# A change to a kernel

A Trainium2 kernel in Tile for eight cores. Each change is traced through the code before it is run; then its result is given, and at the end why.

## The inputs

From the reference program:

~~~python
kernel_name = 'mk_conv_seq_d2_conv_nchw256_r2_6fe9de'
~~~

The reference program's inputs, by name, type and shape, before any split over the cores:

~~~text
x: bfloat16 [8, 128, 32, 32]
L0_conv_norm_w: bfloat16 [128]
L0_conv_norm_b: bfloat16 [128]
L0_conv_wq: bfloat16 [128, 128]
L0_conv_bq: bfloat16 [128]
L0_conv_wk: bfloat16 [128, 128]
L0_conv_bk: bfloat16 [128]
L0_conv_wv: bfloat16 [128, 128]
L0_conv_bv: bfloat16 [128]
L0_conv_wp: bfloat16 [128, 128]
L0_conv_bp: bfloat16 [128]
L1_conv_w1: bfloat16 [49, 32]
L1_conv_b1: bfloat16 [32]
L1_conv_w2: bfloat16 [32, 3]
L1_conv_b2: bfloat16 [3]
L1_conv_wr: bfloat16 [128, 128]
~~~

## The kernel

This version passes the check below.

~~~python
import numpy as np
import ml_dtypes
from concourse import mybir, bass
from concourse.replica_groups import get_cc_xor_peer_info
NP = 35
NQ = 4
ROWS = 126
NB = 11
def input_shard_spec():
    return {"x": (("core_a", "core_b", "hbm"), None, None, None)}
def _spectral():
    p = np.arange(NP)
    n = np.arange(32)
    c0 = 1 / np.sqrt(32 * NP)
    ph = 2 * np.pi * (p[:, None] / NP - n[None, :] / 32)
    interior = c0 * np.cos(ph[..., None] * np.arange(-15, 16)).sum(-1)
    e = ((-1.0) ** n) / np.sqrt(32)
    ac = np.cos(2 * np.pi * 16 * p / NP) / np.sqrt(NP)
    sn = np.sin(2 * np.pi * 16 * p / NP) / np.sqrt(NP)
    at = np.vstack([interior + ac[:, None] * e[None, :], e])
    return at, np.concatenate([sn, [0.0]]), e
def _split(value, n):
    rows = np.zeros((128, n))
    left = np.float32(value)
    for k in range(3):
        rows[k] = np.float32(ml_dtypes.bfloat16(left))
        left = np.float32(left - np.float32(rows[k, 0]))
    return rows
def _consts():
    at, sn, e = _spectral()
    p = np.arange(NP)
    offs = [(i, j) for i in range(-3, 4) for j in range(-3, 4)]
    half = [(i, j) for i, j in offs if i > 0 or (i == 0 and j >= 0)]
    fi = np.array([i for i, _ in half], float)
    fj = np.array([j for _, j in half], float)
    wt = np.array([1.0 if (i, j) == (0, 0) else 2.0 for i, j in half])
    early, mid, fp, fq = {}, {}, {}, {}
    early["ident"] = np.eye(128)
    early["ones"] = np.ones((128, 128))
    early["eps6"] = _split(1e-6, 128)
    early["mean"] = np.full((128, 1), 1 / 128)
    fold = np.zeros((128, 25))
    for k, (i, j) in enumerate(half):
        fold[offs.index((i, j)), k] = 1
        fold[offs.index((-i, -j)), k] = 1
    early["fold"] = fold
    tok = np.arange(1024)
    tn, tm = tok // 32, tok % 32
    ang = 2 * np.pi * (tn[:, None] * fi[None] + tm[:, None] * fj[None]) / 32
    fe = np.concatenate([
        np.cos(ang) / 32, np.sin(ang) / 32,
        at.T[tn, :] * e[tm][:, None],
        at.T[tm, :] * e[tn][:, None],
    ], axis=1)
    mid["fe"] = fe.reshape(8, 128, 122).transpose(1, 0, 2).reshape(128, 8 * 122)
    a144 = np.zeros((128, 144))
    for j in range(4):
        a144[j * 32:(j + 1) * 32, j * 36:(j + 1) * 36] = at.T
    mid["a144"] = a144
    fwd = np.zeros((128, ROWS))
    for j in range(3):
        fwd[j * 33:j * 33 + 32, j * 36:(j + 1) * 36] = at.T
        fwd[j * 33 + 32, j * 36:(j + 1) * 36] = -sn
    mid["fwd"] = fwd
    ext = np.zeros((128, 6, ROWS))
    for k in range(6):
        j, p0 = k // 2, 18 * (k % 2)
        ext[j * 33:j * 33 + 32, k, 108:126] = at.T[:, p0:p0 + 18]
        ext[j * 33 + 32, k, 108:126] = -sn[p0:p0 + 18]
    mid["ext"] = ext.reshape(128, 6 * ROWS)
    mid["snq"] = np.tile(sn[None], (128, 1))
    fx = np.zeros((128, 1024))
    fx[0:36] = at[:, tn] * e[tm][None]
    fx[36:72] = at[:, tm] * e[tn][None]
    s2 = sn[:NP] ** 2
    cko = np.zeros((128, ROWS))
    ck = np.zeros((128, 3, 36))
    for t in range(3):
        a = 2 * np.pi * (fi[:, None] * p[None] + fj[:, None] * t) / NP
        ck[0:25, t, :NP] = np.cos(a)
        ck[25:50, t, :NP] = np.sin(a)
        ck[0:25, t, 35] = np.cos(a) @ s2
        ck[25:50, t, 35] = np.sin(a) @ s2
    cko[:, 0:108] = ck.reshape(128, 108)
    cko[100, 108:126] = 1
    mid["ck"] = cko
    a = 2 * np.pi * fi[:, None] * p[None] / NP
    ck[50:75, 0, :NP] = np.cos(a)
    ck[75:100, 0, :NP] = np.sin(a)
    for h in range(2):
        m = np.zeros((128, ROWS))
        m[:, 108:126] = ck[:, 0, 18 * h:18 * h + 18]
        mid[f"cx{h}"] = m
    total = np.zeros((128, ROWS))
    total[0:25] = wt[:, None]
    total[100:103] = _split(1e-8, ROWS)[0:3]
    mid["total"] = total
    ai = 2 * np.pi * fi[:, None] * p[None] / NP
    aj = 2 * np.pi * fj[:, None] * p[None] / NP
    s35 = sn[:NP][None]
    L = np.zeros((128, 72))
    L[0:25, 0:35], L[25:50, 0:35] = np.cos(ai) * s35, np.sin(ai) * s35
    L[0:25, 36:71], L[25:50, 36:71] = np.cos(aj) * s35, np.sin(aj) * s35
    mid["kl"] = L
    mk = np.zeros((128, 72))
    mk[0:36, 36:72] = 1
    mk[36:72, 0:36] = 1
    mid["mask"] = mk
    rk = np.zeros((128, 86))
    b = 2 * np.pi * fj[:, None] * np.concatenate([3 * np.arange(NB), [33, 34, 35]])[None] / NP
    rk[0:25, 0:14] = wt[:, None] * np.cos(b)
    rk[25:50, 0:14] = -wt[:, None] * np.sin(b)
    rk[50:75, 13] = wt * (np.cos(aj) @ s2 - 1)
    rk[75:100, 13] = -wt * (np.sin(aj) @ s2)
    rk[100, 0:4] = 1
    R = np.zeros((50, 72))
    R[0:25, 0:35], R[25:50, 0:35] = np.cos(ai) * s35, -np.sin(ai) * s35
    R[0:25, 36:71], R[25:50, 36:71] = np.cos(aj) * s35, -np.sin(aj) * s35
    rk[0:50, 14:86] = np.concatenate([wt, wt])[:, None] * R
    mid["rk"] = rk
    ee = np.zeros((108, 12, 32))
    for q in range(36):
        j = q % 3
        ee[j * 36:(j + 1) * 36, q // 3, :] = -sn[q] * np.outer(sn, e)
    ee[72:108, 11, :] += at
    inv = ee[:, :, :, None] * at[35][None, None, None, :]
    for q in range(NP):
        j = q % 3
        inv[j * 36:(j + 1) * 36, q // 3] += at[:, :, None] * at[q][None, None, :]
    inv[107, 11] = 0
    inv = inv.reshape(108, 12, 1024)
    full = np.zeros((ROWS, NB, 1024))
    full[0:108] = inv[:, 0:NB]
    for k in range(4):
        full[108:126, k] = fx[18 * k:18 * k + 18]
    for k in range(6):
        full[108:126, 4 + k] = inv[18 * k:18 * k + 18, 11]
    inv = full.reshape(ROWS, NB, NQ, 1024 // NQ).transpose(0, 2, 1, 3).reshape(ROWS, NB * 1024)
    g8 = np.zeros((128, 128))
    for g in range(16):
        g8[g * 8:(g + 1) * 8, g * 8:(g + 1) * 8] = 1 / 8
    fp["g8"] = g8
    G = np.zeros((128, 3))
    for h in range(4):
        G[h * 25:(h + 1) * 25, 0] = -0.25 * (fi ** 2 + fj ** 2)
        G[h * 25:(h + 1) * 25, 1] = 0.25 * (fj ** 2 - fi ** 2)
        G[h * 25:(h + 1) * 25, 2] = 0.25 * 2 * fi * fj
    fq["g"] = G
    fp["zero1"] = np.zeros((128, 1))
    fq["mhalf"] = np.full((128, 1), -0.5)
    fq["eps8"] = np.full((128, 1), 1e-8)
    fq["tiny"] = np.full((128, 1), 2.0 ** -100)
    return early, mid, inv, fp, fq
def _pack(d, dt):
    off, cols, o = {}, [], 0
    for k, v in d.items():
        off[k] = (o, v.shape[1])
        cols.append(v)
        o += v.shape[1]
    return np.ascontiguousarray(np.concatenate(cols, axis=1).astype(dt)), off
def kernel(tc, ins, outs):
    nc = tc.nc
    bf, f32, i32 = mybir.dt.bfloat16, mybir.dt.float32, mybir.dt.int32
    AF, OP = mybir.ActivationFunctionType, mybir.AluOpType
    AX = mybir.AxisListType.X
    ET = mybir.EngineType
    V, A, P, G = nc.vector, nc.scalar, nc.tensor, nc.gpsimd
    out = outs[0]
    S = 128 ** -0.5
    QW = 1024 // NQ
    early, mid, inv, fp, fq = _consts()
    c1, o1 = _pack(early, ml_dtypes.bfloat16)
    c2, o2 = _pack(mid, ml_dtypes.bfloat16)
    cf, of = _pack(fp, np.float32)
    cg, og = _pack(fq, np.float32)
    d1 = nc.inline_tensor(c1, name="cst1")
    d2 = nc.inline_tensor(c2, name="cst2")
    d3 = nc.inline_tensor(cf, name="cstf")
    d5 = nc.inline_tensor(cg, name="cstg")
    d4 = nc.inline_tensor(np.ascontiguousarray(inv.astype(ml_dtypes.bfloat16)), name="csti")
    with tc.sbuf_pool(name="sb", bufs=1) as sb, tc.psum_pool(name="ps", bufs=1) as ps:
        uid = [0]
        def T(shape, dt=bf, name=None):
            uid[0] += 1
            return sb.tile(shape, dt, name=f"{name or 't'}_{uid[0]}")
        high = [ps.tile([128, 512], f32, name=f"p{k}", offset=2048 * k) for k in range(4, 8)]
        bank = [ps.tile([128, 512], f32, name=f"w{k}", offset=2048 * k)[:] for k in range(4)]
        pair = []
        low = []
        def B(b, c0=0, c1=512):
            if b < 4:
                return bank[b][:, c0:c1]
            return high[b - 4][:, c0:c1]
        def Bb(b, c0=0, c1=1024):
            return B(b, c0 // 2, c1 // 2).bitcast(bf)
        x = T([128, 1024], name="x")
        xsrc = ins["x"][:, :, :, :].rearrange("b c h w -> (b c) (h w)")
        wq, wk, wv, wp, wr = (T([128, 128], name=f"w{i}") for i in range(5))
        t1 = T([128, c1.shape[1]], name="c1")
        tf = T([128, cf.shape[1]], f32, name="cf")
        tg = T([128, cg.shape[1]], f32, name="cg")
        t2 = T([128, c2.shape[1]], name="c2")
        ti = T([ROWS, NB * 1024], name="ci")
        junk = T([128, 512], name="junk")
        ma = T([1, 33], name="ma")
        w2r = T([33, 3], name="w2r")
        w2x = T([33, 4], name="w2x")
        vp = T([128, 8, 129], name="vp")
        w1 = T([49, 32], name="w1")
        kas = T([72, 4, ROWS], name="kas")
        def C(k):
            if k in o1:
                o, w = o1[k]
                return t1[:, o:o + w]
            o, w = o2[k]
            return t2[:, o:o + w]
        def F(k):
            if k in of:
                o, w = of[k]
                return tf[:, o:o + w]
            o, w = og[k]
            return tg[:, o:o + w]
        ident, ones = C("ident"), C("ones")
        def vec(eng, n, dt=bf):
            t = T([128, 1], dt, name=n)
            eng.dma_start(out=t[:], in_=ins[n][:].rearrange("(p o) -> p o", o=1))
            return t
        def warm(n, cols=512, bank=0):
            for _ in range(n):
                P.matmul(B(bank, 0, cols), junk[:, 0:128], junk[:, 0:cols], start=True, stop=True)
        def keep(n):
            for _ in range(n):
                P.matmul(B(3, 256, 512), junk[:, 0:128], junk[:, 0:256], start=False, stop=False, skip_group_check=True)
        order_all = {ET.PE, ET.Activation, ET.DVE, ET.Pool, ET.SP}
        sched = tc.manual_schedule(engines=order_all)
        sched.__enter__()
        zero = T([128, 1], f32, name="zero")
        V.memset(zero[:], 0.0)
        V.memset(junk[:], 0.0)
        A.preload_act_table_set("natural_log_exp_and_others")
        nc.sync.dma_start(out=x[:, 0:512], in_=xsrc[:, 0:512])
        A.dma_start(out=x[:, 512:1024], in_=xsrc[:, 512:1024])
        nc.sync.dma_start(out=wq[:], in_=ins["L0_conv_wq"][:, :])
        A.dma_start(out=tf[:], in_=d3[:, :])
        nc.sync.dma_start(out=t1[:], in_=d1[:, :])
        A.dma_start(out=wk[:], in_=ins["L0_conv_wk"][:, :])
        A.dma_start(out=w2r[0:32, :], in_=ins["L1_conv_w2"][:, :])
        A.dma_start(out=w2r[32:33, :], in_=ins["L1_conv_b2"][:].rearrange("(o p) -> o p", o=1))
        nw = vec(G, "L0_conv_norm_w", f32)
        nb = vec(G, "L0_conv_norm_b")
        bq = vec(G, "L0_conv_bq")
        nc.sync.dma_start(out=wp[:], in_=ins["L0_conv_wp"][:, :])
        nc.sync.dma_start(out=wv[:], in_=ins["L0_conv_wv"][:, :])
        bv = vec(nc.sync, "L0_conv_bv")
        bp = vec(nc.sync, "L0_conv_bp")
        nc.sync.dma_start(out=wr[:], in_=ins["L1_conv_wr"][:, :])
        half = T([128, 1], f32, name="half")
        G.memset(half[:], -0.5)
        G.memset(ma[:, 32:33], 1.0)
        G.memset(vp[:, :, 128:129], 1.0)
        G.dma_start(out=w1[:], in_=ins["L1_conv_w1"][:, :])
        G.dma_start(out=ma[:, 0:32], in_=ins["L1_conv_b1"][:].rearrange("(o p) -> o p", o=1))
        nc.sync.dma_start(out=tg[:], in_=d5[:, :])
        nc.sync.dma_start(out=t2[:], in_=d2[:, :])
        for k in range(NQ):
            nc.sync.dma_start(out=ti[:, NB * QW * k:NB * QW * (k + 1)], in_=d4[:, NB * QW * k:NB * QW * (k + 1)])
        st = T([128, 12], f32, name="st")
        mv = T([128, 3], f32, name="mv")
        for k in range(2):
            V.bn_stats(st[:, 6 * k:6 * k + 6], x[:, 512 * k:512 * k + 512])
        V.bn_aggr(mv[:, 0:2], st[:])
        V.scalar_tensor_tensor(mv[:, 1:2], mv[:, 0:1], mv[:, 0:1], mv[:, 1:2], OP.mult, OP.add)
        V.tensor_scalar_mul(mv[:, 2:3], mv[:, 0:1], -1.0)
        warm(7)
        wg = T([128, 128], name="wg")
        wgn = T([128, 128], name="wgn")
        xT = T([128, 8, 128], name="xT")
        def turn(j0, j1):
            for j in range(j0, j1):
                P.transpose(Bb(6, 128 * j, 128 * j + 128), x[:, 128 * j:128 * j + 128], ident)
        warm(1, bank=2)
        P.matmul(B(7, 1, 2), C("eps6")[0:3, :], ones[0:3, 0:1], start=True, stop=False, skip_group_check=True)
        P.matmul(B(7, 0, 3), F("g8"), mv[:], start=False, stop=True, skip_group_check=True)
        P.matmul(B(1, 0, 128), wq[:], wk[:], start=True, stop=True)
        A.copy(wg[:], B(1, 0, 128))
        A.activation(wgn[:], B(1, 0, 128), AF.Copy, scale=nw[:])
        turn(0, 4)
        wT = T([128, 128], name="wT")
        wpT = wT[:]
        P.transpose(Bb(4, 0, 128), wp[:], ident)
        A.copy(wpT, Bb(4, 0, 128))
        turn(4, 8)
        P.matmul(B(0, 0, 1), wg[:], nb[:], start=True, stop=False)
        P.matmul(B(0, 0, 1), wk[:], bq[:], start=False, stop=False)
        P.matmul(B(4, 256, 384), wv[:], wpT, start=True, stop=True)
        warm(4, 256, bank=2)
        veps = T([128, 1], f32, name="veps")
        V.tensor_scalar(veps[:], B(7, 0, 1), B(7, 2, 3), B(7, 1, 2), OP.mult, OP.add)
        nmean = T([128, 1], name="nmean")
        V.tensor_copy(nmean[:], B(7, 2, 3))
        rstd = T([128, 1], f32, name="rstd")
        G.tensor_tensor(rstd[:], veps[:], half[:], OP.pow)
        G.memset(kas[:], 0.0)
        kern = T([103, 1], name="kern")
        G.memset(kern[:], 1.0)
        G.tensor_copy(w2x[:, 0:3], w2r[:])
        G.tensor_scalar(w2x[:, 3:4], w2r[:, 2:3], -2.0, None, OP.mult)
        wpv = T([128, 128], name="wpv")
        A.copy(wpv[:], B(4, 256, 384))
        wpvn = T([128, 128], name="wpvn")
        A.activation(wpvn[:], B(4, 256, 384), AF.Copy, scale=nw[:])
        wga = T([128, 128], name="wga")
        V.tensor_scalar_mul(wga[:], wgn[:], rstd[:])
        ga = T([128, 1], f32, name="ga")
        V.tensor_mul(ga[:], rstd[:], nw[:])
        wpva = T([128, 128], name="wpva")
        P.matmul(B(0, 0, 1), wga[:], nmean[:], start=False, stop=True)
        P.matmul(B(2, 0, 256), wga[:], x[:, 0:256], start=True, stop=True)
        P.matmul(B(3, 0, 256), wga[:], x[:, 256:512], start=True, stop=True)
        gb = T([128, 1], name="gb")
        V.scalar_tensor_tensor(gb[:], nmean[:], ga[:], nb[:], OP.mult, OP.add)
        apb = T([128, 1], f32, name="apb")
        V.tensor_mul(apb[:], B(0, 0, 1), ga[:])
        V.tensor_scalar_mul(wpva[:], wpvn[:], rstd[:])
        h = T([128, 1024], name="h")
        V.tensor_scalar(h[:, 0:256], B(2, 0, 256), ga[:], apb[:], OP.mult, OP.add)
        A.activation(h[:, 256:512], B(3, 0, 256), AF.Identity, bias=apb[:], scale=ga[:])
        bias_bc = T([128, 128], name="bias")
        for k, (b, w) in enumerate(((gb[:], wpv[:]), (bv[:], wpT), (bp[:], ident))):
            P.matmul(B(7, 128, 256), b.to_broadcast([128, 128]), w, start=(k == 0), stop=(k == 2))
        wrT = T([128, 128], name="wrT")
        w1f = T([25, 32], name="w1f")
        P.matmul(B(7, 384, 416)[0:25, :], C("fold")[0:49, :], w1[:], start=True, stop=True)
        P.transpose(Bb(7, 896, 1024), wr[:], ident)
        V.tensor_copy(bias_bc[:], B(7, 128, 256))
        def project(k):
            for j in range(4):
                P.matmul(B((4, 5)[k], 128 * j, 128 * j + 128), x[:, 128 * (4 * k + j):128 * (4 * k + j) + 128], wpva[:],
                         start=True, stop=True)
            V.tensor_tensor(vp[:, 4 * k:4 * k + 4, 0:128], B((4, 5)[k]).rearrange("p (j c) -> p j c", j=4),
                            bias_bc[:].unsqueeze(1).to_broadcast([128, 4, 128]), OP.add)
        project(0)
        rr = T([128, 8], f32, name="rr")
        s_ = [T([128, 128], name=f"s{i}") for i in range(8)]
        E = [[T([128, 2, 512], name=f"E{ih}_{jp}") for jp in range(4)] for ih in range(2)]
        withx = (True, True, True, True, False, False, True, False)
        fe = C("fe")
        AV = ((4, 0), (4, 1), (4, 2), (5, 0), (6, 0), (6, 1), (5, 1), (4, 0))
        def av_ap(i, n=129):
            b, o = AV[i]
            return B(b, 129 * o, 129 * o + n)
        def scores_first():
            for jj in range(2):
                P.matmul(B(jj), x[:, 128 * jj:128 * jj + 128], h[:, 0:512], start=True, stop=True)
                A.activation(E[0][0][:, jj, :], B(jj), AF.Exp, bias=F("zero1"), scale=S)
        def scores(ih, jp, dg=None):
            for jj in range(2):
                j = 2 * jp + jj
                P.matmul(B(2 * (jp % 2) + jj), x[:, 128 * j:128 * j + 128], h[:, 512 * ih:512 * ih + 512],
                         start=True, stop=(dg is None))
                if dg is not None:
                    P.matmul(B(2 * (jp % 2) + jj), ones, dg[:].rearrange("p t c -> p (t c)"), start=False, stop=True)
            src = pair[jp % 2].rearrange("p (j i) -> p j i", j=2)
            for i0, i1 in ((0, 512),) if (ih, jp) != (1, 3) else ((0, 256), (256, 512)):
                A.activation(E[ih][jp][:, :, i0:i1], src[:, :, i0:i1], AF.Exp, bias=F("zero1"), scale=S)
        def values(ih, jp, ts=(0, 1, 2, 3), js=(0, 1)):
            turns = [(jj, t) for t in ts for jj in js]
            for jj, t in turns:
                i = 4 * ih + t
                first = jp == 0 and jj == 0 and i in (0, 3, 4, 7)
                P.matmul(av_ap(i), E[ih][jp][:, jj, 128 * t:128 * t + 128], vp[:, 2 * jp + jj, :],
                         start=first, stop=(jp == 3 and jj == 1), skip_group_check=True)
        def normalize(tiles):
            for i in tiles:
                if withx[i]:
                    V.scalar_tensor_tensor(s_[i][:], av_ap(i, 128), rr[:, i:i + 1], xT[:, i, :], OP.mult, OP.add)
                else:
                    A.activation(s_[i][:], av_ap(i, 128), AF.Copy, scale=rr[:, i:i + 1])
        def inverse_sums(i0, n):
            b, o = AV[i0]
            V.reciprocal(rr[:, i0:i0 + n], B(b, 129 * o, 129 * (o + n)).rearrange("p (k c) -> p k c", c=129)[:, :, 128])
        def pieces(i):
            return [s_[i][:]] + ([] if withx[i] else [xT[:, i, :]])
        def centre(tiles, last=7):
            for i in tiles:
                P.matmul(B(7, 0, 122), s_[i][:], fe[:, 122 * i:122 * i + 122], start=(i == 0), stop=(i == last))
        def centre_x():
            for k in range(8):
                if not withx[k]:
                    P.matmul(B(7, 0, 122), xT[:, k, :], fe[:, 122 * k:122 * k + 122], start=False, stop=False)
        U = [T([128, 12, 33], name=f"U{k}") for k in range(3)]
        Vt = T([99, 12, 128], name="Vt")
        xe = T([128, 72], name="xe")
        un = T([128, 1], f32, name="un")
        mag = T([128, 25], name="mag")
        sq = T([128, 50], f32, name="sq")
        m2 = T([128, 25], f32, name="m2")
        lm = T([128, 25], f32, name="lm")
        def along_w():
            for i in range(8):
                ap = B(i // 2, (i % 2) * 144, (i % 2) * 144 + 144)
                pc = pieces(i)
                for k, src in enumerate(pc):
                    P.matmul(ap, src, C("a144"), start=(i % 2 == 0 and k == 0), stop=(k == len(pc) - 1), skip_group_check=True)
        def magnitude_a():
            A.activation(sq[:], B(7, 0, 50), AF.Square, bias=F("zero1"))
            V.tensor_add(m2[:], sq[:, 0:25], sq[:, 25:50])
        def magnitude_b():
            V.tensor_copy(xe[:], B(7, 50, 122))
            V.tensor_copy(un[:], B(7, 85, 86))
            A.activation(lm[:], m2[:], AF.Ln, bias=F("tiny"))
            A.activation(mag[:], lm[:], AF.Exp, bias=F("zero1"), scale=0.5)
        scores_first()
        V.tensor_copy(w1f[:], B(7, 384, 416)[0:25, :])
        V.tensor_copy(wrT[:], Bb(7, 896, 1024))
        wrT = wrT[:]
        project(1)
        pair += [ps.tile([128, 1024], f32, name=f"pair{k}", offset=4096 * k)[:] for k in range(2)]
        bank[:] = [pair[k // 2][:, 512 * (k % 2):512 * (k % 2) + 512] for k in range(4)]
        scores(0, 1)
        values(0, 0, (0, 1, 2), (0,))
        scores(0, 2)
        values(0, 0, (0, 1, 2), (1,))
        P.matmul(B(7), wga[:], x[:, 512:1024], start=True, stop=True)
        V.tensor_scalar(h[:, 512:1024], B(7), ga[:], apb[:], OP.mult, OP.add)
        V.tensor_copy(xT[:], Bb(6).rearrange("p (j c) -> p j c", j=8))
        scores(0, 3)
        values(0, 0, (3,))
        values(0, 1)
        scores(1, 0)
        values(0, 2)
        scores(1, 1)
        values(0, 3)
        inverse_sums(0, 3)
        inverse_sums(3, 1)
        normalize((3, 0, 1, 2))
        scores(1, 2)
        values(1, 0, (0, 1))
        scores(1, 3)
        values(1, 0, (2, 3))
        values(1, 1, (0, 1))
        values(1, 2, (0, 1))
        values(1, 1, (2, 3))
        values(1, 3, (0, 1))
        inverse_sums(4, 2)
        normalize((4, 5))
        values(1, 2, (2, 3))
        values(1, 3, (2, 3))
        inverse_sums(6, 1)
        inverse_sums(7, 1)
        normalize((6, 7))
        centre((0, 1, 2, 3))
        centre_x()
        centre((4, 5, 6, 7))
        bad = T([128, 16], name="bad")
        G.tensor_scalar(bad[:, 0:8], rr[:], 1e-30, None, OP.is_lt)
        G.tensor_scalar(bad[:, 8:16], rr[:], 1e30, None, OP.is_gt)
        P.matmul(B(6, 448, 464)[0:1, :], ones[:, 0:1], bad[:], start=True, stop=True)
        flag_t = T([1, 8], i32, name="flag")
        V.tensor_reduce(flag_t[:, 0:1], B(6, 448, 464)[0:1, :], AX, OP.max)
        warm(2, 256, 5)
        magnitude_a()
        low.append(ps.tile([128, 2048], f32, name="low", offset=0))
        pair[:] = [low[0][:, 1024 * k:1024 * k + 1024] for k in range(2)]
        bank[:] = [low[0][:, 512 * k:512 * k + 512] for k in range(4)]
        cen = T([25, 1], name="cen")
        xs = T([72, 128], name="xs")
        hid = T([33, 1], name="hid")
        prv, pra = B(7, 4, 6)[0:100, :], B(5, 256, 258)[0:100, :]
        def u_evac(eng, k):
            src = low[0][:].rearrange("c (b x) -> c b x", b=4)[:, :, 0:288].rearrange("c b (n q) -> c q b n", q=36)[:, 12 * k:12 * k + 12]
            eng(U[k][:, :, 0:32].rearrange("c q (b n) -> c q b n", b=4), src)
        VB, XB, RB = (0, 5, 6), (5, 1, 2), (3, 4)
        def v_mm(k, bs=range(4)):
            for b in bs:
                P.matmul(B(VB[k], 128 * b, 128 * b + 128)[0:99, :], U[k][:, 3 * b:3 * b + 3, :].rearrange("c q n -> c (q n)"), wrT,
                         start=True, stop=True)
        def v_evac(eng, k, b=0, n=4):
            eng(Vt[:, 4 * k + b:4 * k + b + n, :].rearrange("p b c -> p (b c)"), B(VB[k], 128 * b, 128 * (b + n))[0:99, :])
        def fwd(k, start, stop):
            n = 3 if k == 2 else 4
            P.matmul(B(XB[k], 0, 128 * n)[0:ROWS, :], C("fwd")[0:99, :], Vt[:, 4 * k:4 * k + n, :].rearrange("p b c -> p (b c)"),
                     start=start, stop=stop, skip_group_check=True)
        def fwd_half(b):
            P.matmul(B(XB[1], 128 * b, 128 * b + 256)[0:ROWS, :], C("fwd")[0:99, :], Vt[:, 4 + b:6 + b, :].rearrange("p b c -> p (b c)"),
                     start=False, stop=(b == 2), skip_group_check=True)
        def fwd_ext(b, start, stop):
            k = b - 4
            P.matmul(B(XB[b // 4], 128 * (b % 4), 128 * (b % 4) + 128)[0:ROWS, :], C("ext")[0:99, ROWS * k:ROWS * k + ROWS], Vt[:, 11, :],
                     start=start, stop=stop, skip_group_check=True)
        late = [(i, k, src) for i in range(4, 8) for k, src in enumerate(pieces(i))]
        def residual(ns):
            for n in ns:
                i, k, src = late[n]
                P.matmul(B(RB[1], 128 * (i % 4), 128 * (i % 4) + 128), src, ident, start=(n == 0), stop=False,
                         skip_group_check=True)
        def residual_first():
            for i in range(4):
                P.matmul(B(RB[0], 128 * i, 128 * i + 128), s_[i][:], ident, start=(i == 0), stop=False, skip_group_check=True)
        def front():
            along_w()
            magnitude_b()
        front()
        flag = nc.values_load(flag_t[0:1, 0:1], engines=[ET.PE, ET.Activation, ET.DVE], min_val=0, max_val=2048)
        with tc.If(flag > 0):
            for ih in range(2):
                dg = T([128, 4, 128], name="dg")
                for t in range(4):
                    i0 = 512 * ih + 128 * t
                    for k in range(2):
                        P.matmul(B(2 * (t % 2) + k), h[:, i0:i0 + 128], x[:, 512 * k:512 * k + 512], start=True, stop=True)
                    m1 = T([128, 1], f32, name="m1")
                    V.tensor_reduce(m1[:], pair[t % 2], AX, OP.max, negate=True)
                    V.tensor_scalar_mul(dg[:, t, :], ident, m1[:])
                for jp in range(4):
                    scores(ih, jp, dg)
                    values(ih, jp)
                if ih == 0:
                    inverse_sums(0, 3)
                    inverse_sums(3, 1)
                else:
                    inverse_sums(4, 2)
                    inverse_sums(6, 1)
                    inverse_sums(7, 1)
                normalize(range(4 * ih, 4 * ih + 4))
                centre(range(4 * ih, 4 * ih + 4), 8)
            centre_x()
            magnitude_a()
            front()
        for k in (2, 1, 0):
            V.tensor_scalar_mul(U[k][:, :, 32], C("snq")[:, 12 * k:12 * k + 12], un[:])
        P.matmul(B(7, 2, 3)[0:33, :], ma[:], ones[0:1, 0:1], start=True, stop=False, skip_group_check=True)
        P.matmul(B(7, 0, 1)[0:25, :], mag[:], C("mean"), start=False, stop=True, skip_group_check=True)
        P.matmul(B(5, 0, 128)[0:72, :], xe[:], wrT, start=True, stop=True)
        residual((0, 1))
        u_evac(A.copy, 2)
        V.tensor_copy(cen[:], B(7, 0, 1)[0:25, :])
        V.tensor_copy(xs[:], B(5, 0, 128)[0:72, :])
        P.matmul(B(7, 2, 3)[0:32, :], w1f[:], cen[:], start=False, stop=True, skip_group_check=True)
        V.tensor_scalar_max(hid[:], B(7, 2, 3)[0:33, :], 0.0)
        v_mm(2, (0, 1))
        residual((2, 3))
        hb = hid[:].to_broadcast([33, 100])
        P.matmul(prv, hb, w2x[:, 0:2], start=False, stop=True, skip_group_check=True)
        P.matmul(pra, hb, w2x[:, 2:4], start=False, stop=True, skip_group_check=True)
        v_mm(2, (2, 3))
        u_evac(A.copy, 1)
        u_evac(A.copy, 0)
        g = F("g")[0:100, :]
        z1, e8 = F("zero1")[0:100, :], F("eps8")[0:100, :]
        pk = B(6, 0, NB)[0:ROWS, :]
        bank[:] = [ps.tile([128, 512], f32, name=f"x{k}", offset=2048 * k)[:] for k in range(4)]
        v_mm(0)
        la = T([100, 3], f32, name="la")
        A.activation(la[:, 0:2], pra, AF.Exp, bias=z1)
        A.activation(la[:, 2:3], la[:, 0:1], AF.Square, bias=e8)
        v_mm(1)
        residual((4, 5, 6))
        residual_first()
        v_evac(A.copy, 2)
        p0, p1 = prv[:, 0:1], prv[:, 1:2]
        r2 = T([100, 2], f32, name="r2")
        V.tensor_scalar(r2[:, 0:1], p0, p0, 2.0 ** -126, OP.mult, OP.max)
        p1g = T([100, 1], f32, name="p1g")
        V.tensor_scalar_add(p1g[:], p1, 2.0 ** -56)
        V.scalar_tensor_tensor(r2[:, 1:2], p1g[:], p1g[:], r2[:, 0:1], OP.mult, OP.add)
        rin = T([100, 1], f32, name="rin")
        G.tensor_tensor(rin[:], r2[:, 1:2], F("mhalf")[0:100, :], OP.pow)
        u1 = T([100, 2], f32, name="u1")
        V.tensor_mul(u1[:, 0:1], p0, g[:, 2:3])
        V.scalar_tensor_tensor(u1[:, 1:2], p1g[:], g[:, 1:2], u1[:, 0:1], OP.mult, OP.add)
        sd = T([100, 2], f32, name="sd")
        V.tensor_scalar(sd[:, 0:1], la[:, 1:2], la[:, 2:3], g[:, 0:1], OP.add, OP.mult)
        V.scalar_tensor_tensor(sd[:, 1:2], la[:, 1:2], la[:, 2:3], u1[:, 1:2], OP.subtract, OP.mult)
        v_evac(V.tensor_copy, 1, 0, 2)
        v_evac(V.tensor_copy, 1, 2, 2)
        v_evac(A.copy, 0, 0, 2)
        A.activation(kern[0:100, :], rin[:], AF.Exp, bias=sd[:, 0:1], scale=sd[:, 1:2])
        v_evac(A.copy, 0, 2, 2)
        fwd(2, True, False)
        fwd_ext(8, False, False)
        fwd_ext(9, False, True)
        for b in range(4, 8):
            fwd_ext(b, b == 4, False)
        fwd_half(0)
        rk = T([101, 86], name="rk")
        V.tensor_tensor(rk[:], C("rk")[0:101, :], kern[0:101, :].to_broadcast([101, 86]), OP.mult)
        ksum = B(7, 128, 129)[0:ROWS, :]
        P.matmul(ksum, C("total")[0:103, :], kern[:], start=True, stop=True)
        rs = T([ROWS, 1], f32, name="rs")
        V.reciprocal(rs[:], ksum)
        P.matmul(pk, C("ck")[0:101, :], rk[:, 0:NB], start=True, stop=False, skip_group_check=True)
        for h in range(2):
            P.matmul(pk[:, 4 + h:10:2], C(f"cx{h}")[0:100, :], rk[0:100, 11:14], start=False, stop=(h == 1), skip_group_check=True)
        Kf = T([ROWS, NB], f32, name="Kf")
        V.tensor_scalar_mul(Kf[:], pk, rs[:])
        pl = B(0, 0, 72)[0:72, :]
        P.matmul(pl, C("kl")[0:50, :], rk[0:50, 14:86], start=True, stop=True)
        fwd_half(2)
        V.tensor_tensor(kas[:, :, 108:126], pl.rearrange("p (b i) -> p b i", b=4),
                        C("mask")[0:72, :].rearrange("p (b i) -> p b i", b=4), OP.mult)
        fwd(0, True, False)
        Y = T([ROWS, NB, 128], name="Y")
        def apply_dve(b0, n):
            V.tensor_tensor(Y[:, b0:b0 + n, :], B(XB[b0 // 4], 128 * (b0 % 4), 128 * (b0 % 4 + n))[0:ROWS, :].rearrange("p (b c) -> p b c", b=n),
                            Kf[:, b0:b0 + n].unsqueeze(2).to_broadcast([ROWS, n, 128]), OP.mult)
        def apply_act(b):
            A.activation(Y[:, b, :], B(XB[b // 4], 128 * (b % 4), 128 * (b % 4) + 128)[0:ROWS, :], AF.Copy,
                         scale=Kf[:, b:b + 1])
        for b in (8, 9, 10):
            apply_act(b)
        apply_dve(4, 2)
        apply_dve(6, 2)
        def couple():
            for b in range(4):
                P.matmul(B(XB[0], 128 * b, 128 * b + 128)[0:ROWS, :], kas[:, b, :], xs[:], start=False, stop=(b == 3),
                         skip_group_check=True)
        y = [T([128, QW], name=f"y{k}") for k in range(NQ)]
        ev = [T([128, 8, QW], name=f"ev{k}") for k in range(NQ)]
        own = out[0, :, :, :].rearrange("c h w -> c (h w)")
        others = out[1:8, :, :, :].rearrange("b c h w -> c b (h w)")
        order = [8, 4, 5, 9, 6, 7, 10, 0, 1, 2, 3]
        turns = (0, 2, 1, 3)
        for n, k in enumerate(turns):
            c0 = QW * k
            py = B(RB[c0 // 512], c0 % 512, c0 % 512 + QW)
            for t, b in enumerate(order):
                if n == 0 and t == 0:
                    couple()
                    apply_dve(0, 2)
                    apply_dve(2, 2)
                P.matmul(py, Y[:, b, :], ti[:, NB * c0 + QW * b:NB * c0 + QW * (b + 1)], start=False, stop=(t == NB - 1),
                         skip_group_check=True)
            (A.copy if n != 1 else V.tensor_copy)(y[k][:], py)
            A.dma_start(out=own[:, c0:c0 + QW], in_=y[k][:])
        sched.__exit__(None, None, None)
        with tc.collective(replica_groups=[list(range(8))], shared_outs=[e[:] for e in ev], sems=NQ) as cc:
            for arm in tc.SwitchCoreId([ET.Pool, ET.SP]):
                r = arm.logical % 8
                if r == 0:
                    cc.wait_entry_barrier(synchronizes=[e[:] for e in ev])
                    for k in turns:
                        cc.wait_inc(cc.sems[k], 3 * 16 + 4 * 8, acquire=[ev[k][:]])
                        nc.sync.dma_start(out=others[:, :, QW * k:QW * (k + 1)], in_=ev[k][:, 1:8, :])
                else:
                    info = get_cc_xor_peer_info(arm.logical, r, node_id_4=arm.node_id_4)
                    for k in turns:
                        cc.remote_dma(ev[k][:, r, :], y[k][:], remote_sem=cc.sems[k], pid=info.peer_pid,
                                      routing_id=info.peer_routing_id, dma_engine_mask=info.peer_dma_mask)
~~~

## The check

Each version is built for the chip and then run in the instruction-level simulator with its race detector on. The run must end, and the outputs must be finite and agree with the reference within bounds. A version can fail by a data race, a semaphore race, a deadlock, NaN or inf, wrong values, a read of memory that it has not written, or a refusal by the build. The simulator fills memory that was never written with NaN and refuses most reads of bytes that still belong to an earlier tile. Tile gives a tile its slot at its first write; tiles of one tag take their slots in the order in which the code first writes them, while other ready work may be reordered; a deadlock over slots is found when the kernel is built.

## Change 1, to the kernel above

~~~diff
--- before.py
+++ after.py
@@ -458,7 +458,6 @@
         P.matmul(B(6, 448, 464)[0:1, :], ones[:, 0:1], bad[:], start=True, stop=True)
         flag_t = T([1, 8], i32, name="flag")
         V.tensor_reduce(flag_t[:, 0:1], B(6, 448, 464)[0:1, :], AX, OP.max)
-        warm(2, 256, 5)
         magnitude_a()
         low.append(ps.tile([128, 2048], f32, name="low", offset=0))
         pair[:] = [low[0][:, 1024 * k:1024 * k + 1024] for k in range(2)]
@@ -563,11 +562,11 @@
         V.tensor_scalar(r2[:, 0:1], p0, p0, 2.0 ** -126, OP.mult, OP.max)
         p1g = T([100, 1], f32, name="p1g")
         V.tensor_scalar_add(p1g[:], p1, 2.0 ** -56)
+        u1 = T([100, 2], f32, name="u1")
+        V.tensor_mul(u1[:, 0:1], p0, g[:, 2:3])
         V.scalar_tensor_tensor(r2[:, 1:2], p1g[:], p1g[:], r2[:, 0:1], OP.mult, OP.add)
         rin = T([100, 1], f32, name="rin")
         G.tensor_tensor(rin[:], r2[:, 1:2], F("mhalf")[0:100, :], OP.pow)
-        u1 = T([100, 2], f32, name="u1")
-        V.tensor_mul(u1[:, 0:1], p0, g[:, 2:3])
         V.scalar_tensor_tensor(u1[:, 1:2], p1g[:], g[:, 1:2], u1[:, 0:1], OP.mult, OP.add)
         sd = T([100, 2], f32, name="sd")
         V.tensor_scalar(sd[:, 0:1], la[:, 1:2], la[:, 2:3], g[:, 0:1], OP.add, OP.mult)
~~~

### Trace

1. Hunk by hunk.
 - Hunk 1 deletes `warm(2, 256, 5)`: two `start=True` matmuls of 128 output partitions into `B(5, 0, 256)`, that is PSUM bank 5, columns 0-255. No SBUF tile, tag or index changes.
 - Hunk 2 moves the allocation `u1 = T([100, 2], f32, ...)` and `V.tensor_mul(u1[:, 0:1], p0, g[:, 2:3])` above the second `r2` instruction. It touches `u1`, bank 7 (through `p0`) and `tg`.

2. Hunk 2. Does the moved multiply read something unwritten? `p0` is `prv[:, 0:1]`, already read by the `r2[:, 0:1]` line above it. `g` is assigned before `v_mm(0)` and its bytes come from the `tg` DMA. `u1` is a fresh bufs=1 tile with its own name. Its column 0 is still written before `V.scalar_tensor_tensor(u1[:, 1:2], ...)` reads it.

3. Hunk 2, order. All of these lines are on the Vector queue, and Pool's `rin` still follows `r2[:, 1:2]` in the text, with Tile emitting that wait. The multiply has one PSUM input (`p0`) and one SBUF input, which is legal. It only starts `rin` one instruction later. Nothing breaks here.

4. Hunk 1. The product was zero, as `junk` is memset to 0, so no data is lost. But a matmul with `start=True` also clears written bits. Which later writer of bank 5 uses `start=False`? Here is the order on bank 5 after `project(1)`:
 - `values` for i=3 at `AV` (5, 0), columns 0-128, and i=6 at (5, 1), columns 129-257. Each covers 128 partitions.
 - formerly `warm(2, 256, 5)`.
 - `P.matmul(B(5, 0, 128)[0:72, :], xe[:], wrT, start=True, stop=True)`.
 - `P.matmul(pra, hb, w2x[:, 2:4], start=False, stop=True, ...)` with `pra = B(5, 256, 258)[0:100, :]`.

5. What bits does `pra` find? The Trainium skill's PSUM page says a starting matmul clears the whole bank only on the 32-partition quadrants that it writes. The `xe` matmul has M=72, so it clears ⌈72/32⌉·32 = 96 partitions: 0-95. `pra` has 100 partitions, so partitions 96-99 lie in quadrant 3, which `xe` leaves alone.

6. Were the bits of columns 256-257 set in quadrant 3? Tile i=6 occupies 129..257 and is written on all 128 partitions by `values(1, ...)`, so they are set. Previously `warm` with M=128 cleared all four quadrants and set only columns 0-255, leaving 256-257 clear; then `pra` overwrote them. Now no matmul clears quadrant 3 of bank 5 between them. `centre`, `along_w` and the flag matmul use banks 7, 0-3 and 6; `residual` uses bank 4. In bank 5 the `If` body would only rewrite tiles i=3 and i=6, tile 6 last.

7. What is added? Column 256 is offset 127 of tile 6, an unnormalised value channel. Column 257 is offset 128, the product with `vp[:, :, 128:129]`, which is memset to 1.0: the softmax denominator over 1024 tokens, with no max subtracted. With moderate scores it is of order 1000.

8. Follow rows 96-99. `A.activation(la[:, 0:2], pra, AF.Exp, bias=z1)` gives `la[:, 1]` = exp(about 1000), beyond fp32, so inf. Rows 96-99 are h=3, half indices 21-24, the offsets (3,0) to (3,3); `g[:, 0]` is -0.25·(9+fj²), negative. So `sd[:, 0]` = -inf, and `sd[:, 1]` is (inf - `la2`)·u1: ±inf, or NaN if `la2` overflowed too.

9. `kern` = Exp(rin·sd1 + sd0). Where u1 is positive this is inf - inf = NaN; where negative, exp(-inf) = 0. The factors are -2.25·p1 for (3,0) and 4.5·p0 for (3,3), so escaping NaN in all four rows needs particular signs. A NaN in `kern` enters `rk[0:100, 11:14]` and the `cx` matmuls, whose contraction spreads it into `Kf` and the output. Even in the escape case an inf has occurred in `la`.

10. Is `prv` hit likewise? It sits in bank 7, columns 4-5, and bank 7's clears are unchanged by this diff.

11. Weighing: hunk 2 is harmless. Removing the warm matmuls removes the only clearing of quadrant 3 of bank 5 before `pra` accumulates. This holds on every schedule, as Tensor writes land in issue order. The forecast is inf in `la` and most likely NaN downstream; finite wrong values are the lesser alternative.

Verdict before the run: it produces NaN or inf (chance of passing: 4 in 100).

### Result

The version produced NaN or inf.

~~~text
concourse.bass_interp.WorkerFailure: Worker process crashed during simulation: 1 (exit code 1), 2 (exit code 1), 3 (exit code 1), 4 (exit code 1), 5 (exit code 1), 6 (exit code 1), 7 (exit code 1), 8 (exit code 1)
Worker 1 raised bass_rust.NonfiniteError: dt.float32@p5_101_set+256:[[512, 100], [1, 2]]_acted has 8 nonfinite elements, 4%
(The other workers' errors are in this exception's `raised`, and on stderr.)
~~~

## Trying a fix

Steps 5 and 6 found this: in `p5_101_set+256`, 8 nonfinite of 100 by 2 fits rows 96-99, both columns. `pra` must clear its own bits. `prv` has the same slip: the 33-partition `ma` matmul leaves `centre`'s bits on rows 64-99. Both need `start=True`.

~~~diff
--- before.py
+++ after.py
@@ -541,6 +541,6 @@
         residual((2, 3))
         hb = hid[:].to_broadcast([33, 100])
-        P.matmul(prv, hb, w2x[:, 0:2], start=False, stop=True, skip_group_check=True)
-        P.matmul(pra, hb, w2x[:, 2:4], start=False, stop=True, skip_group_check=True)
+        P.matmul(prv, hb, w2x[:, 0:2], start=True, stop=True, skip_group_check=True)
+        P.matmul(pra, hb, w2x[:, 2:4], start=True, stop=True, skip_group_check=True)
         v_mm(2, (2, 3))
         u_evac(A.copy, 1)
~~~

Each product now clears all four quadrants and overwrites its 100 rows. The clears touch bits, not data; the sums behind `cen`, `hid` and `xs` are finished, and `hid` orders their Vector reads first. Later matmuls in banks 5 and 7 start afresh. Values of `prv` change on rows 64-99, which feed only column 13 of `rk`, so the outputs should move slightly towards the reference. No space or count changes; the moved multiply remains harmless. Chance of passing: 94 in 100.

The patched version passed the check.

The pass confirms that the two `start=True` flags together remove the nonfinite values; the patched version was not run on a chip. The patch cures the fault at the accumulating matmul, adds no order and keeps both hunks of the change. The `pra` flag alone answers the message. "Both need `start=True`" is a reading of the code for `prv`, which no run tested alone, nor did one measure outputs moving "slightly towards the reference".

## Why change 1 failed

The PSUM written-bit rule, taken from the Trainium skill's PSUM page, decides the case: a starting matmul clears its bank's bits only on the 32-partition quadrants that it writes, and a matmul without the flag adds where a bit is set. Before the change, the full-width `warm` matmuls in bank 5 were the protection.

On a chip the harm is real: the skill page gives these bits as measured on trn2, so the same sums would be added (not run).

The trace in hindsight. The forecast was right, by the right cause. Steps 5 and 6 decided it.

Step 7's "of order 1000" was a guess about the inputs. The result settles that nonfinite values arise at the Exp that reads `pra`, and the count fits both columns, where step 8 followed only `la[:, 1]`.

Step 10 stopped at unchanged clears. The slip that the try names on `prv` was therefore already in the passing kernel, whose check did not show it. The patched version removes it by the page's rule, but no run shows its effect.

To carry over. When a seemingly idle `start=True` matmul is removed, list the later `start=False` writers of its bank that are meant to overwrite old data. In every 32-partition quadrant of such an output, a remaining clear (or, on trn2, a VectorE memset of the region to 0.0) must come after the last earlier write that set bits in the output's columns. Round the clearing matmul's M up to a multiple of 32 to see which quadrants it clears.
